# A change to a kernel

A Trainium2 kernel in raw Bass. Each change is traced through the code before it is run; then its result is given, and at the end why.

## The inputs

From the reference program:

~~~python
kernel_name = 'mk_prb_d2_jaxref_r8_5c1fb0'
~~~

The reference program's inputs, by name, type and shape:

~~~text
L0_attn_x: float32 [16, 256, 128]
L0_attn_q_w: float32 [128, 128]
L0_attn_q_b: float32 [128]
L0_attn_k_w: float32 [128, 128]
L0_attn_k_b: float32 [128]
L0_attn_v_w: float32 [128, 128]
L0_attn_v_b: float32 [128]
L0_attn_out_w: float32 [128, 128]
L0_attn_out_b: float32 [128]
L0_attn_proj: float32 [32, 8]
L0_attn_gamma: float32 [128]
L0_attn_beta: float32 [128]
L0_ffn_wqkv: float32 [2, 128, 1536]
L0_ffn_q_scale: float32 [2, 64]
L0_ffn_k_scale: float32 [2, 64]
L0_ffn_wo: float32 [2, 512, 128]
L0_ffn_ln_g: float32 [2, 128]
L0_ffn_ln_b: float32 [2, 128]
L0_ffn_w1: float32 [2, 128, 682]
L0_ffn_b1: float32 [2, 682]
L0_ffn_w2: float32 [2, 341, 128]
L0_ffn_b2: float32 [2, 128]
L1_attn_Wk: float32 [128, 128]
L1_attn_bk: float32 [128]
L1_attn_Wq: float32 [128, 128]
L1_attn_bq: float32 [128]
L1_attn_Wv: float32 [128, 128]
L1_attn_bv: float32 [128]
L1_attn_Wo: float32 [128, 128]
L1_attn_bo: float32 [128]
L1_ffn_Wr: float32 [128, 8]
L1_ffn_rb: float32 [8]
L1_ffn_W1: float32 [8, 128, 256]
L1_ffn_W2: float32 [8, 256, 128]
L1_ffn_W3: float32 [8, 128, 256]
L1_ffn_Ws1: float32 [128, 256]
L1_ffn_Ws2: float32 [256, 128]
L1_ffn_Ws3: float32 [128, 256]
~~~

## The kernel

This version passes the check below. Parts that the changes do not touch are left out, as marked.

~~~python
from contextlib import ExitStack
import numpy as np
import concourse.bass as bass
from concourse import mybir
ALU = mybir.AluOpType
ACT = mybir.ActivationFunctionType
AX = mybir.AxisListType
F32 = mybir.dt.float32
BF16 = mybir.dt.bfloat16
I32 = mybir.dt.int32
P = 128
BATCHES, SEQ, D = 16, 256, 128
G = 2
T = G * SEQ
TT = T // P
TURNS = BATCHES // G
FH, FD, FM = 16, 8, 32
LH, LD, WIN, DEPTH = 8, 64, 64, 2
INNER = LH * LD
HID = int(D * 4 * 2 / 3)
# ... lines 21 to 104 left out
def build(nc, w, x, out):
    with ExitStack() as ctx:
        def sb(name, shape, dt=F32):
            return ctx.enter_context(nc.sbuf_tensor(name, shape, dt))
        bank = [ctx.enter_context(nc.psum_tensor(f"bank{i}", [P, 512], F32)) for i in range(8)]
        sem = {n: ctx.enter_context(nc.semaphore(n)) for n in COUNTS}
# ... lines 111 to 114 left out
        x_in_sem = ctx.enter_context(nc.semaphore("x_loaded"))
        stored = ctx.enter_context(nc.semaphore("stored"))
        cleared = ctx.enter_context(nc.semaphore("values_cleared"))
        W = {}
# ... lines 119 to 133 left out
        phibias = sb("phibias", [P, 1])
        x_in = sb("x_in", [P, TT, D])
# ... lines 136 to 141 stand in the diff
        rs = sb("rs", [P, 64])
# ... lines 143 to 149 stand in the diff
        heads = sb("heads", [P, G, 2 * SEQ])
        res = sb("res", [P, TT, D])
        lsq = sb("lsq", [P, 2, T])
        lc = sb("lc", [P, 8, T])
        ls = sb("ls", [P, 2, T])
# ... lines 155 to 160 stand in the diff
        loT = mh
        xB = sb("xB", [P, T])
        cen = sb("cen", [P, T])
# ... lines 164 to 166 left out
        hid = fqs[:, 0:3, :]
        xn2T = sb("xn2T", [P, T])
        lsb = [ls[:, 0, :], ls[:, 1, :], cen[:], xn2T[:]]
        lrec = ls[:, :, 0:SEQ]
        aqk, arest = fqs[:, 0:2, :], fqs[:, 2:4, :]
# ... lines 172 to 179 left out
        PLACES = [[(w_, st_, g) for g in range(len(QPART)) for w_, (st_, at) in enumerate(((qst, QPART), (kst, KPART)))
                   if at[g] == level] for level in range(3)]
# ... lines 182 to 188 stand in the diff
        anmT = sb("anmT", [2 * AH, T], BF16)
        apr = [x[:, 4 + i, :] for x in (phi, lc) for i in range(4)]
# ... lines 191 to 203 left out
        RINGS = {"short": range(0, 6), "long": range(6, 8), "quad": range(0, 4), "norm": range(4, 8), "rows": [4, 7, 5, 6], "wide": [4, 5, 6, 0], "wide1": [4, 5, 7, 0],
                 "five": range(0, 5), "seven": [0, 1, 2, 3, 4, 7, 5], "acc": [6], "tail": [7, 5], "spare": [7]}
# ... lines 206 to 212 stand in the diff
        def job(name, k, freed_by, count, ahead=0):
            ring = ("quad", "wide", "quad", "wide1")[k // 4] if name == "loc_max" else "long" if (name, k) in LONG else RING_OF[name] if name in RING_OF else "short"
# ... lines 215 to 221 stand in the diff
                if quad % 4 == 0:
                    job("favor_pv", quad // 4, "favor_att", quad // 4 + 1)
# ... lines 224 to 231 left out
        for l in range(DEPTH):
# ... lines 233 to 252 left out
            for n in range(5):
# ... lines 254 to 259 left out
                if l == 1 and n == 3:
                    job("favor_out", 0, "favor_res", 1)
                if n >= 1:
                    job("loc_den", k - 1, "loc_rec", k)
                    job("loc_pv", k - 1, "loc_o", k)
# ... lines 265 to 276 left out
            else:
                job("glu_cen", 0, "glu_sq", 2)
                for c in range(3):
# ... lines 280 to 282 left out
                        job("glu_var", 1, "glu_var", 2)
# ... lines 284 to 289 stand in the diff
            job("att_qk", i, "att_qk", i + 1)
        job("att_v", 0, "att_v", 1)
# ... lines 292 to 315 left out
        job("att_nmT", 0, "att_nmT", 1)
        unit_jobs(EX)
        for b in range(G):
# ... lines 319 to 327 stand in the diff
        def counters(eng, it):
            def now(name, count):
                return COUNTS[name] * (it + 1) + count
            def prior(name, count=None):
# ... lines 332 to 338 stand in the diff
        @block.sync
        def _(sp):
            for n in COUNTS:
                sp.sem_inc(sem[n], COUNTS[n])
            sp.sem_inc(stored, 16)
            for n, ap in w.items():
                if n != "ones2":
                    sp.dma_start(W[n] if n in ("rotary", "block8", "projT") else W[n][:], ap).then_inc(loaded, 16)
# ... lines 347 to 352 stand in the diff
                    sp.dma_start(kst[r0:r0 + 2, :, :], w["ones2"].rearrange("a (h t) -> a h t", h=AH // 2)).then_inc(
                        sem["stack_in"], 16)
                for level, ready in enumerate(("att_part1", "att_part2", "att_part3")):
                    sp.wait_ge(sem[ready], now(ready, 1))
                    for w_, st_, g in PLACES[level]:
                        for odd in range(2):
# ... lines 359 to 368 stand in the diff
                for odd in range(2):
                    r0 = 64 * odd + STACK
                    sp.dma_start(qst[r0:r0 + 2, :, :], dnm.rearrange("a (h o) t -> o a h t", o=2)[odd]).then_inc(
                        sem["nm_in"], 16)
                dst = out[it]
                sp.wait_ge(sem["result"], now("result", 1))
                sp.dma_start(dst, res[:]).then_inc(stored, 16)
            sp.wait_ge(stored, 16 * (TURNS + 1))
        N_LOADS = len(W)
        @block.gpsimd
        def _(pool):
            pool.wait_ge(loaded, 16 * N_LOADS)
            nc.gpsimd.memset(hT[:], 0.0).then_inc(started, 1)
# ... lines 382 to 390 left out
            for it in range(TURNS):
                now, prior, freed = counters(pool, it)
                def rotate(l):
                    for p, (qk, g) in enumerate(PAIRS):
                        m, c = 4 * l + p, 4 * qk + 2 * g
                        pool.wait_ge(sem["loc_c"], now("loc_c", 2 * m + 2))
                        nc.gpsimd.tensor_tensor(lc[:, c, :], lc[:, c, :], lsb[2 * (m % 2)],
                                                ALU.subtract).then_inc(sem["loc_rot"], 1)
                        nc.gpsimd.tensor_tensor(lc[:, c + 1, :], lc[:, c + 1, :], lsb[2 * (m % 2) + 1],
                                                ALU.add).then_inc(sem["loc_rot"], 1)
# ... lines 401 to 403 left out
                rows = lambda i: W["rows"][:, i, :].unsqueeze(1).broadcast_to([P, TT, D])
                nc.gpsimd.tensor_tensor(res[:], res[:], rows(2), ALU.mult).then_inc(sem["pool_step"], 1)
                pool.wait_ge(sem["pool_step"], now("pool_step", 1))
                nc.gpsimd.tensor_tensor(res[:], res[:], rows(3), ALU.add).then_inc(sem["pool_step"], 1)
                pool.wait_ge(sem["pool_step"], now("pool_step", 2))
                pool.wait_ge(sem["x_kept"], now("x_kept", 1))
                nc.gpsimd.tensor_tensor(x1[:], x1[:], res[:], ALU.add).then_inc(sem["favor_done"], 1)
                pool.wait_ge(sem["att_part2"], now("att_part2", 1))
                nc.gpsimd.tensor_tensor(parts[:, :, 2, :], arest, parts[:, :, 1, :],
                                        ALU.subtract).then_inc(sem["att_part3"], 1)
                for q in range(1, EX + 1):
# ... lines 415 to 417 left out
                    nc.gpsimd.tensor_tensor(xw[q % 2], xn2T[:], wide_w[q % 2], ALU.mult).then_inc(sem["moe_xw"], 1)
        @block.tensor
        def _(pe):
# ... lines 421 to 437 left out
            def transpose4(o, src, name):
                for j in range(TT):
                    last = nc.tensor.transpose(o[:, j * P:(j + 1) * P], src[:, j, :], I[:])
                last.then_inc(sem[name], 1)
            def turn_input(it):
                now, prior, freed = counters(pe, it)
                pe.wait_ge(*freed("xnT"))
                pe.wait_ge(sem["xn"], now("xn", 1))
                transpose4(bank_of("xnT"), xn, "xnT_ps")
            def favor_queries(it):
                now, prior, freed = counters(pe, it)
                pe.wait_ge(sem["xnT"], now("xnT", 1))
                for i in range(2):
                    pe.wait_ge(*freed("favor_qk", i))
                    o = bank_of("favor_qk", i)
                    mm(o[:], W["fw"][:, i, :], xnT[:], start=True, stop=True).then_inc(sem["favor_qk_ps"], 1)
            def favor_values(it):
                now, prior, freed = counters(pe, it)
                pe.wait_ge(*freed("favor_v"))
# ... lines 457 to 461 left out
            def att_project(it, b):
                now, prior, freed = counters(pe, it)
# ... lines 464 to 474 left out
            for it in range(TURNS):
                now, prior, freed = counters(pe, it)
# ... lines 477 to 502 left out
                def favor_pv(quad):
                    b, c = divmod(quad, 4)
                    if c == 0:
                        pe.wait_ge(*freed("favor_pv", b))
                        pe.wait_ge(sem["favor_v"], now("favor_v", 1))
# ... lines 508 to 525 left out
                def favor_project():
                    pe.wait_ge(*freed("favor_out"))
                    o = bank_of("favor_out")
# ... lines 529 to 534 left out
                                      start=(side == 0), stop=(side == 1))
                    last.then_inc(sem["favor_out_ps"], 1)
                for l in range(DEPTH):
                    h = hT[:, :, 0:SEQ]
                    pe.wait_ge(sem["hT"], now("hT", 2 * (l + 1)))
                    def sums(g):
                        if g == 0:
                            pe.wait_ge(*freed("loc_ss", l))
                        pe.wait_ge(sem["loc_sq"], now("loc_sq", 8 * l + 4 * g + 4))
                        for qk in range(2):
# ... lines 545 to 554 left out
                               start=True, stop=True).then_inc(sem["loc_raw_ps"], 1)
# ... lines 556 to 561 left out
                    def values(j):
                        pe.wait_ge(*freed("loc_v", TT * l + j))
                        b, t = divmod(j, 2)
                        mm(bank_of("loc_v", TT * l + j)[:], hT[:, b, t * P:(t + 1) * P],
# ... lines 566 to 593 left out
                    for g in range(2):
# ... lines 595 to 600 left out
                        for bt in range(TT):
                            b, t = divmod(bt, 2)
                            q0, c0 = b * SEQ + t * P, bt * P
                            for ab in range(2):
                                c = 2 * g + ab
                                for u in range(1 + t):
                                    k0, m = (b * SEQ + (u + 1) * WIN, WIN) if t else (q0, P)
                                    for i in range(4):
                                        r = slice(32 * i, 32 * i + 32)
                                        ins = mm(bank_of("loc_max", k + i)[u * WIN:u * WIN + m, c0:c0 + P],
                                                 lc[r, c, q0 + u * WIN:q0 + u * WIN + m], lc[r, 4 + c, k0:k0 + P],
                                                 start=False, stop=(ab == 1), skip_group_check=True)
                                        if bt == TT - 1 and ab == 1 and u == 1:
                                            ins.then_inc(sem["loc_max_ps"], 1)
                        if g == 0:
                            favor_heads(l, "nmT")
                    def maxima_rows(g):
                        pe.wait_ge(*freed("loc_nmT", 2 * l + g))
# ... lines 619 to 626 left out
                    def loc_sT(k):
# ... lines 628 to 642 left out
                        if k % 2 == 0:
                            pe.wait_ge(sem["loc_nmT"], now("loc_nmT", 2 * l + g + 1))
                        for kt, (c0, q0, nq) in enumerate(spans):
                            for i in range(4):
                                r = slice(32 * i, 32 * i + 32)
                                ins = mm(bank_of("loc_sT", 4 * k + i)[:, c0:c0 + nq], W["nmrow"][r, 0, :],
                                         lnmT[r, g, t + q0:t + q0 + nq], start=False, stop=True, skip_group_check=True)
                                if kt == 1:
                                    ins.then_inc(sem["loc_sT_ps"], 1)
                    def loc_pv(k):
# ... lines 653 to 662 left out
                        pe.wait_ge(*freed("loc_pv", k))
# ... lines 664 to 671 left out
                        last.then_inc(sem["loc_pv"], 1)
# ... lines 673 to 692 left out
                    if l == 0:
# ... lines 694 to 707 left out
                        pe.wait_ge(sem["glu_rs"], now("glu_rs", l + 1))
# ... lines 709 to 714 left out
                        for c, (r0, m) in enumerate(HC):
                            pe.wait_ge(*freed("glu_g", 3 * l + c))
                            o = bank_of("glu_g", 3 * l + c)
                            mm(o[0:m, :], w1s[:, l, HID + r0:HID + r0 + m], cen[:], start=True, stop=True).then_inc(sem["glu_g_ps"], 1)
                            pe.wait_ge(*freed("glu_a", 3 * l + c))
                            o = bank_of("glu_a", 3 * l + c)
                            mm(o[0:m, :], w1s[:, l, r0:r0 + m], cen[:], start=True, stop=True).then_inc(sem["glu_a_ps"], 1)
                    else:
# ... lines 723 to 728 left out
                        for c, (r0, m) in enumerate(HC):
# ... lines 730 to 743 left out
                            if c == 1:
                                pe.wait_ge(*freed("glu_rb", 1))
                                o = bank_of("glu_rb", 1)
                                pe.wait_ge(sem["glu_rs"], now("glu_rs", 2))
                                for j in range(TT):
                                    last = mm(o[:, j * P:(j + 1) * P], rs[:, j:j + 1].broadcast_to([P, P]), I[:],
# ... lines 750 to 757 left out
                    else:
                        for j in range(TT):
                            mm(o[:, j * P:(j + 1) * P], xB[:, j * P:(j + 1) * P], I[:], start=(j == 0), stop=False,
# ... lines 761 to 764 left out
                                last = mm(o[:, j * P:(j + 1) * P], hid[0:m, c, j * P:(j + 1) * P],
                                          W["w2"][0:m, 1, c, :], start=False, stop=(c == 2), skip_group_check=True)
# ... lines 767 to 776 stand in the diff
                for j in range(TT):
                    last = mm(o[:, j * EX:(j + 1) * EX], xn2T[:, j * P:(j + 1) * P], W["wr"][:],
# ... lines 779 to 784 left out
                pe.wait_ge(*freed("att_v"))
                o = bank_of("att_v")
# ... lines 787 to 819 left out
                def att_max(pair):
# ... lines 821 to 824 left out
                    for qt in range(2):
                        for odd in range(2):
                            o = bank_of("att_max", 2 * pair + odd)
                            r = slice(64 * odd, 64 * odd + STACK)
                            ins = mm(o[:, qt * SEQ:(qt + 1) * SEQ], qst[r, hh, t + qt * P:t + qt * P + P],
                                     kst[r, hh, t:t + SEQ], start=True, stop=True)
                            if qt == 1:
                                ins.then_inc(sem["att_max_ps"], 1)
# ... lines 833 to 862 left out
                pe.wait_ge(*freed("att_nmT"))
# ... lines 864 to 873 left out
                def att_sT(pair):
                    b, hh = divmod(pair, AH // 2)
                    t = b * SEQ
                    for odd in range(2):
                        pe.wait_ge(*freed("att_sT", 2 * pair + odd))
                    for kt in range(2):
                        for odd in range(2):
                            o = bank_of("att_sT", 2 * pair + odd)
                            r = slice(64 * odd, 64 * odd + STACK + 2)
                            ins = mm(o[:, kt * SEQ:(kt + 1) * SEQ], kst[r, hh, t + kt * P:t + kt * P + P],
                                     qst[r, hh, t:t + SEQ], start=True, stop=True)
                            if kt == 1:
                                ins.then_inc(sem["att_sT_ps"], 1)
                def att_pv(quad):
                    b, i = divmod(quad, 4)
                    if i == 0:
                        pe.wait_ge(*freed("att_pv", b))
                        pe.wait_ge(sem["att_v"], now("att_v", 1))
                    o = bank_of("att_pv", b)
                    pe.wait_ge(sem["att_p"], now("att_p", 4 * quad + 4))
# ... lines 894 to 904 left out
                for pair in range(G * AH // 2 + 2):
                    if pair < G * AH // 2:
                        att_sT(pair)
                    if pair >= 2 and pair % 2 == 1:
# ... lines 909 to 919 stand in the diff
                else:
                    att_project(it, 1)
        @block.scalar
        def _(act):
# ... lines 924 to 926 left out
            def shifted(src, name, k):
                A(hT[0:64, :, 0:SEQ], src[0:64, :].rearrange("p (b t) -> p b t", b=G), ACT.Copy).then_inc(sem[name], 1)
                A(hT[64:P, :, 1:SEQ + 1], src[64:P, :].rearrange("p (b t) -> p b t", b=G), ACT.Copy).then_inc(sem[name], 1)
# ... lines 930 to 946 stand in the diff
                    for c in range(8):
# ... lines 948 to 952 left out
                        if l == 0 and c % 4 == 1:
                            if c == 1:
                                act.wait_ge(sem["att_pv"], prior("att_pv"))
                            else:
                                act.wait_ge(x_in_sem, it * 16 + 16)
                                act.wait_ge(sem["result"], prior("result"))
                                A(x1[:], x_in[:], ACT.Copy).then_inc(sem["x_kept"], 1)
# ... lines 960 to 965 left out
                    for j in range(TT):
                        n = TT * l + j
                        act.wait_ge(sem["loc_v_ps"], now("loc_v_ps", n + 1))
                        if l:
                            act.wait_ge(sem["loc_pv"], now("loc_pv", 4))
                        A(lv[:, j, :], bank_of("loc_v", n)[:], ACT.Copy).then_inc(sem["loc_v"], 1)
# ... lines 972 to 974 left out
                    if l == 0:
                        act.wait_ge(sem["final_ps"], prior("final_ps"))
                    A(heads[:, l, :], bank_of("favor_pv", l)[:], ACT.Copy).then_inc(sem["favor_sums"], 1)
                    for k in range(16 * l, 16 * l + 16):
                        if k % 8 == 0:
                            g = k // 8 % 2
                            act.wait_ge(sem["loc_nmT_ps"], now("loc_nmT_ps", 2 * l + g + 1))
                            A(lnmT[:, g, :], bank_of("loc_nmT", 2 * l + g)[:, 0:256].bitcast(BF16), ACT.Copy).then_inc(
                                sem["loc_nmT"], 1)
                        act.wait_ge(sem["loc_sT_ps"], now("loc_sT_ps", k + 1))
                        if k >= 8:
                            act.wait_ge(sem["loc_pv"], now("loc_pv", k // 4 - 1))
                        A(lp[k % 8], bank_of("loc_sT", k)[:, 0:LSPAN], ACT.Exp).then_inc(sem["loc_p"], 1)
                    for b in range(G):
                        t = slice(b * SEQ, (b + 1) * SEQ)
                        act.wait_ge(sem["loc_x"], now("loc_x", 2 * l + b + 1))
                        A(hT[0:64, b, 0:SEQ], xB[0:64, t], ACT.Copy).then_inc(sem["glu_h"], 1)
                        A(hT[64:P, b, 1:SEQ + 1], xB[64:P, t], ACT.Copy).then_inc(sem["glu_h"], 1)
                    if l == 0:
                        act.wait_ge(sem["glu_cen"], now("glu_cen", l + 1))
                        A(csq, cen[:], ACT.Square).then_inc(sem["glu_sq"], 1)
# ... lines 996 to 1002 left out
                    else:
# ... lines 1004 to 1006 left out
                        A(cen[:], bank_of("glu_rb", 1)[:], ACT.Copy).then_inc(sem["glu_gain"], 1)
# ... lines 1008 to 1010 left out
                              bias=b1s[0:m, 7 + 2 * c:8 + 2 * c]).then_inc(sem["glu_gate"], 1)
# ... lines 1012 to 1017 stand in the diff
                    act.wait_ge(sem["att_qk_ps"], now("att_qk_ps", i + 1))
# ... lines 1019 to 1021 left out
                act.wait_ge(sem["stack_in"], prior("stack_in"))
# ... lines 1023 to 1039 left out
                act.wait_ge(sem["route_T_ps"], now("route_T_ps", 1))
                A(wT, bank_of("route_T")[0:3 * EX, 0:256].bitcast(BF16), ACT.Copy).then_inc(sem["route_T"], 1)
# ... lines 1042 to 1047 stand in the diff
                        act.wait_ge(sem["att_nmT_ps"], now("att_nmT_ps", 1))
                        act.wait_ge(sem["nm_out"], prior("nm_out"))
                        A(anmT[:], bank_of("att_nmT")[0:2 * AH, 0:256].bitcast(BF16), ACT.Copy).then_inc(sem["att_nmT"], 1)
                for k in range(G * AH):
# ... lines 1052 to 1054 left out
                    A(apr[k % 8], bank_of("att_sT", k)[:], ACT.Exp).then_inc(sem["att_p"], 1)
                    if k == 21:
                        act.wait_ge(sem["att_pv"], now("att_pv", 4))
                        act.wait_ge(sem["favor_out_ps"], now("favor_out_ps", 1))
# ... lines 1059 to 1066 stand in the diff
            dve.wait_ge(loaded, 16 * N_LOADS)
            dve.wait_ge(started, 9)
            done = [0]
            def made(ins):
                done[0] += 1
                ins.then_inc(prep, 1)
# ... lines 1073 to 1078 left out
            for l in range(DEPTH):
                for qk in range(2):
                    for i, (trig, half) in enumerate(((0, 0), (1, 1), (0, 1), (1, 0))):
                        ins = V.tensor_scalar(rot[:, l, qk, i, :], W["rotary"][:, 2 * qk + trig, :],
                                              W["cols"][:, 2 + 4 * l + 2 * qk + half:3 + 4 * l + 2 * qk + half],
                                              None, ALU.mult)
                    made(ins)
# ... lines 1086 to 1090 left out
            made(V.tensor_tensor(b1s[:, :], bank[0][:, 0:12], W["b1"][:], ALU.add))
            assert done[0] == 12, done
            V.tensor_tensor(W["rows"][:, 3, :], W["rows"][:, 3, :], W["rows"][:, 6, :], ALU.add)
            made(V.memset(mv[:], 1.0))
            dve.wait_ge(prep_ps, 3)
            for g in range(2):
                ins = V.tensor_copy(w1s[:, 1, g * HID:(g + 1) * HID], bank[1 + g][:, 0:HID])
            made(ins)
            step = [0]
            def link(ins):
                step[0] += 1
                ins.then_inc(sem["vec_step"], 1)
                dve.wait_ge(sem["vec_step"], COUNTS["vec_step"] + step[0])
            def rsqrt(n):
                a, y, t = ra[:, 0:n], rs[:, 0:n], rt[:, 0:n]
                link(V.tensor_scalar(y.bitcast(I32), a.bitcast(I32), -0.5, 0x5F3759DF, ALU.mult, ALU.add))
                link(V.scalar_tensor_tensor(t, a, -0.1875, y, ALU.mult, ALU.mult))
                link(V.tensor_tensor(t, t, y, ALU.mult))
                link(V.scalar_tensor_tensor(y, t, 0.5625, y, ALU.add, ALU.mult))
                link(V.scalar_tensor_tensor(t, a, 64.0 / 9.0, y, ALU.mult, ALU.mult))
                link(V.tensor_tensor(t, t, y, ALU.mult))
                link(V.scalar_tensor_tensor(t, t, -10.0 / 3.0, t, ALU.add, ALU.mult))
                return V.scalar_tensor_tensor(y, t, 5.0, y, ALU.add, ALU.mult)
            def moments(src):
                for j in range(TT):
                    ins = V.bn_stats(st[:, j, :], src[:, j, :])
                link(ins)
                V.tensor_copy(rt[:, 0:1], W["ident"][:, 0:1])
                for j in range(TT):
                    ins = V.bn_aggr(mv[:, j, :], st[:, j, :])
                link(ins)
            def scale(src, dst, at):
                for j in range(TT):
                    ins = V.tensor_scalar(dst[:, j, :], src[:, j, :], mv[:, j, 0:1], rs[:, at + j:at + j + 1],
                                          ALU.subtract, ALU.mult)
                return ins
            def norm(src, dst, eps):
                moments(src)
                link(V.tensor_scalar(ra[:, 0:TT], mv[:, :, 1], eps, None, ALU.add))
                link(rsqrt(TT))
# ... lines 1131 to 1148 stand in the diff
                    share = ftm[:].rearrange("p t d -> p (t d)")
                    dve.wait_ge(sem["favor_den"], now("favor_den", b + 1))
                    link(V.reciprocal(share, bank_of("favor_pv", b)[:]))
# ... lines 1152 to 1161 left out
                for l in range(DEPTH):
                    for p, (qk, g) in enumerate(PAIRS):
# ... lines 1164 to 1168 left out
                        dve.wait_ge(sem["loc_raw_ps"], now("loc_raw_ps", 2 * m + 1))
                        if p == 0:
                            if l:
                                dve.wait_ge(sem["loc_sT_ps"], now("loc_sT_ps", 16))
                            else:
                                dve.wait_ge(sem["att_pv"], prior("att_pv"))
# ... lines 1175 to 1178 left out
                        dve.wait_ge(sem["loc_raw_ps"], now("loc_raw_ps", 2 * m + 2))
                        V.tensor_tensor(part[0], raw[1], tab(1), ALU.mult)
                        V.tensor_tensor(v3(lc[:, c + 1, :]), raw[1], tab(2), ALU.mult).then_inc(sem["loc_c"], 1)
                        if m == 0:
# ... lines 1183 to 1185 left out
                            dve.wait_ge(sem["att_pv"], prior("att_pv"))
                            for j in range(TT):
                                z = avz[:, j, :, :].rearrange("p h e -> p (h e)")
                                for i in range(4):
                                    ins = V.tensor_tensor(
# ... lines 1191 to 1193 left out
                            ins.then_inc(sem["favor_v"], 1)
                    dve.wait_ge(sem["loc_sum_ps"], now("loc_sum_ps", l + 1))
                    V.tensor_scalar(ra[:, 0:64], bank_of("loc_sum", l)[:, 0:64], 1e-24, None, ALU.max).then_inc(sem["loc_sum"], 1)
# ... lines 1197 to 1203 left out
                    V.tensor_tensor(lr3[:, :, 2, :], rest, lr3[:, :, 1, :], ALU.subtract).then_inc(sem["loc_rs"], 1)
# ... lines 1205 to 1213 left out
                    for g in range(2):
# ... lines 1215 to 1222 left out
                        link(V.tensor_scalar(hi, mx, -1.0, None, ALU.mult))
                        V.scalar_tensor_tensor(lo, mx, -1.0, hi, ALU.mult, ALU.subtract).then_inc(sem["loc_nm"], 1)
                    favor_out(l)
                    for n in range(4):
# ... lines 1227 to 1231 left out
                        dve.wait_ge(sem["loc_pv"], now("loc_pv", k + 1))
                        V.tensor_tensor(loT[:, 2 * g:2 * g + 2, b * SEQ:(b + 1) * SEQ],
                                        bank_of("loc_pv", k)[:].rearrange("p (a t) -> p a t", a=2),
                                        lrec[:, k % 2, :].unsqueeze(1).broadcast_to([P, 2, SEQ]),
                                        ALU.mult).then_inc(sem["loc_o"], 1)
                        if k == 5:
                            dve.wait_ge(sem["favor_out_ps"], now("favor_out_ps", 1))
                            dve.wait_ge(stored, it * 16 + 16)
                            V.tensor_tensor(res[:], bank_of("favor_out")[:].rearrange("p (t d) -> p t d", t=TT), xn[:],
# ... lines 1241 to 1246 stand in the diff
                        V.tensor_tensor(xB[:, t], bank_of("loc_wo", n)[:, 0:SEQ], (xB if l else xnT)[:, t],
                                        ALU.add).then_inc(sem["loc_x"], 1)
                    if l == 0:
                        dve.wait_ge(sem["glu_mean_ps"], now("glu_mean_ps", l + 1))
                        dve.wait_ge(sem["glu_h"], now("glu_h", 4))
                        V.tensor_tensor(cen[:].rearrange("p (b t) -> p b t", b=G), hT[:, :, 0:SEQ],
                                              bank_of("glu_mean", l)[:].rearrange("p (b t) -> p b t", b=G),
                                              ALU.subtract).then_inc(sem["glu_cen"], 1)
                    favor_heads(l, "mean")
# ... lines 1256 to 1265 stand in the diff
                        scale(res, res, TT).then_inc(sem["favor_norm"], 1)
                    if l == 0:
                        dve.wait_ge(sem["glu_rb_ps"], now("glu_rb_ps", l + 1))
                        V.tensor_tensor(cen[:], cen[:], bank_of("glu_rb", l)[:], ALU.mult).then_inc(sem["glu_hn"], 1)
                        favor_heads(l, "gain")
                        for c, (r0, m) in enumerate(HC):
# ... lines 1272 to 1274 left out
                            V.scalar_tensor_tensor(hid[0:m, c, :], bank_of("glu_a", n)[0:m, :],
                                                         b1s[0:m, 6 * l + 2 * c:6 * l + 2 * c + 1],
                                                         gate[0:m, n % 2, :], ALU.add, ALU.mult).then_inc(sem["glu_hid"], 1)
                    else:
                        dve.wait_ge(sem["glu_gain"], now("glu_gain", 1))
                        def scaled_g(c):
                            m = HC[c][1]
                            dve.wait_ge(sem["glu_g_ps"], now("glu_g_ps", 4 + c))
                            V.tensor_tensor(glu_gates[c][0:m, :], bank_of("glu_g", 3 + c)[0:m, :], cen[0:m, :],
                                            ALU.mult).then_inc(sem["glu_gs"], 1)
                        def scaled_a(c):
                            m = HC[c][1]
                            dve.wait_ge(sem["glu_a_ps"], now("glu_a_ps", 4 + c))
                            V.tensor_tensor(hid[0:m, c, :], bank_of("glu_a", 3 + c)[0:m, :], cen[0:m, :],
                                            ALU.mult).then_inc(sem["glu_as"], 1)
                        def hidden(c):
# ... lines 1291 to 1293 left out
                            V.scalar_tensor_tensor(hid[0:m, c, :], hid[0:m, c, :], b1s[0:m, 6 + 2 * c:7 + 2 * c],
                                                   glu_gates[c][0:m, :], ALU.add, ALU.mult).then_inc(sem["glu_hid"], 1)
# ... lines 1296 to 1305 left out
                    if l == 0:
                        V.scalar_tensor_tensor(xB[:], bank_of("glu_out", 0)[:], W["cols"][:, 12:13], xB[:],
                                               ALU.add, ALU.add).then_inc(sem["glu_x"], 1)
# ... lines 1309 to 1315 stand in the diff
                rank = W["rank"][:].unsqueeze(1).broadcast_to([P, TT, EX])
# ... lines 1317 to 1320 left out
                link(V.tensor_tensor(choice, logits, W["rb"][:].unsqueeze(1).broadcast_to([P, TT, EX]), ALU.add))
                for hot in (one, two):
                    link(V.tensor_reduce(rsm[:, 0, :], choice, AX.X, ALU.max))
                    link(V.tensor_tensor(tmp, choice, wide(rsm[:, 0, :]), ALU.is_equal))
                    link(V.tensor_tensor(tmp, tmp, rank, ALU.mult))
                    link(V.tensor_reduce(rsm[:, 1, :], tmp, AX.X, ALU.max))
                    link(V.tensor_tensor(hot, rank, wide(rsm[:, 1, :]), ALU.is_equal))
                    if hot is one:
                        link(V.scalar_tensor_tensor(choice, one, -3e38, choice, ALU.mult, ALU.add))
                for i, hot in enumerate((one, two)):
                    link(V.tensor_tensor(tmp, hot, logits, ALU.mult))
                    link(V.tensor_reduce(rsm[:, 6 + i, :], tmp, AX.X, ALU.add))
                link(V.tensor_tensor(rsm[:, 0, :], rsm[:, 6, :], rsm[:, 7, :], ALU.max))
                V.tensor_tensor(rsm[:, 2, :], rsm[:, 6, :], rsm[:, 0, :], ALU.subtract)
                V.tensor_tensor(rsm[:, 3, :], rsm[:, 7, :], rsm[:, 0, :], ALU.subtract).then_inc(sem["route_d"], 1)
                dve.wait_ge(sem["att_v_ps"], now("att_v_ps", 1))
                for j in range(TT):
                    z = avz[:, j, :, :].rearrange("p h e -> p (h e)")
                    for i in range(4):
                        ins = V.tensor_tensor(
# ... lines 1341 to 1343 left out
                ins.then_inc(sem["att_v"], 1)
                dve.wait_ge(sem["att_part1"], now("att_part1", 1))
                V.tensor_tensor(arest, aqk, parts[:, :, 0, :], ALU.subtract).then_inc(sem["att_rest"], 1)
# ... lines 1347 to 1359 left out
                V.tensor_tensor(wf3[:, :, 2, :], rest, wf3[:, :, 1, :], ALU.subtract).then_inc(sem["route_w"], 1)
# ... lines 1361 to 1369 left out
                V.tensor_tensor(x1[:], x1[:], by_row(5), ALU.add).then_inc(sem["moe_base"], 1)
# ... lines 1371 to 1384 left out
                link(V.tensor_scalar(anm[:, :, 0, :], amx[:], -1.0, None, ALU.mult))
# ... lines 1386 to 1393 stand in the diff
                    if b:
# ... lines 1395 to 1398 left out
                if it + 1 == TURNS:
# ... lines 1400 to 1471 left out
~~~

## The check

Each version is built for the chip and then run in the instruction-level simulator with its race detector on. The run must end, and the outputs must be finite and agree with the reference within bounds. A version can fail by a data race, a semaphore race, a deadlock, NaN or inf, wrong values, a read of memory that it has not written, or a refusal by the build. The simulator fills memory that was never written with NaN and refuses most reads of bytes that still belong to an earlier tile. The race detector takes semaphore waits and drains, with what follows from them, as order. Queue order serves between TensorE's matmuls and transposes, except in the row-tile case below; on another engine it does not order a compute instruction's write after an earlier compute instruction's read, whatever the distance. It also counts as data races, when nothing orders them, two engines on one PSUM bank and 32-partition quadrant, reads included; two matmuls from different row tiles of one tiling mode into one bank and quadrant; and two Pool instructions in which different Q7 cores both read or both write the same 16 partitions, the cores being counted from each operand's start partition. A wait on an engine's compute instruction covers its earlier compute instructions. Most reads of SBUF or PSUM bytes last written under another tensor's name are refused, padding included.

## Change 1, to the kernel above

~~~diff
--- before.py
+++ after.py
@@ -136,6 +136,9 @@
         x1 = sb("x1", [P, TT, D])
         st = sb("st", [P, TT, 6])
         mv = sb("mv", [P, TT, 2])
+        st_in = sb("st_in", [P, TT, 6])
+        mv_in = sb("mv_in", [P, TT, 2])
+        rs_in = sb("rs_in", [P, TT])
         xn = sb("xn", [P, TT, D])
         xnT = sb("xnT", [P, T])
         hT = sb("hT", [P, G, SEQ + 1])
@@ -143,7 +146,6 @@
         ra = sb("ra", [P, 64])
         rt = sb("rt", [P, 64])
         fqs = sb("fqs", [P, 4, T])
-        fqk, fsq = fqs[:, 0:2, :], fqs[:, 2:4, :]
         phi = sb("phi", [P, 8, T])
         fp = sb("fp", [P, 4, 384])
         ftm = sb("ftm", [P, TT, D])
@@ -155,6 +157,7 @@
         lr3 = sb("lr3", [P, TT, 8, 16], BF16)
         lrT = sb("lrT", [48, T], BF16)
         lv = sb("lv", [P, TT, INNER])
+        fqk, fsq = lv[:, 0:2, :], lv[:, 2:4, :]
         lmx = sb("lmx", [P, TT, 4, 2])
         lnm = sb("lnm", [P, 2, TT, 4, 32], BF16)
         lnmT = sb("lnmT", [P, 2, T], BF16)
@@ -182,7 +185,7 @@
         wf3 = sb("wf3", [P, TT, 3, EX], BF16)
         wT = lrT[0:3 * EX, :]
         wide_w = [lsq[:, 0, :], lsq[:, 1, :]]
-        xw = [xnT[:], xB[:]]
+        xw = [cen[:], xB[:]]
         avz = sb("avz", [P, TT, AH, 32])
         amx = sb("amx", [P, TT, AH])
         anm = sb("anm", [P, TT, 2, AH], BF16)
@@ -206,7 +209,7 @@
         RING_OF = {"favor_pv": "long", "att_pv": "tail", "loc_ss": "long",
                    "loc_sT": "quad", "loc_wo": "quad", "loc_den": "norm", "final": "acc",
                    "route_T": "seven", "moe_g": "seven", "moe_w": "seven", "moe_u": "seven", "att_max": "seven",
-                   "att_nmT": "seven", "xnT": "five", "favor_qk": "five", "favor_v": "spare", "att_v": "acc", "att_sT": "five", "loc_pv": "norm", "loc_nmT": "rows", "favor_out": "norm"}
+                   "att_nmT": "seven", "favor_v": "spare", "att_v": "acc", "att_sT": "five", "loc_pv": "norm", "loc_nmT": "rows", "favor_out": "norm"}
         turns_of = {n: 0 for n in RINGS}
         LONG = [("glu_var", 1), ("glu_rb", 1)]
         last_in, first_in, AT = {}, {}, {}
@@ -215,7 +218,7 @@
             i = RINGS[ring][turns_of[ring] % len(RINGS[ring])]
             turns_of[ring] += 1
             AT[name, k] = (i, last_in[i] if i in last_in else None, ahead)
-            last_in[i] = (freed_by, count, ahead)
+            last_in[i] = (freed_by, count, ahead, last_in[i] if i in last_in else None)
         def favor_jobs(*slot):
             if slot in FAVOR_AT:
                 quad = FAVOR_AT[slot]
@@ -284,6 +287,9 @@
                     if c == 1:
                         job("glu_rb", 1, "glu_gain", 1)
             job("glu_out", l, "x1" if l else "glu_x", 1)
+        job("xnT", 0, "hT", 2, ahead=1)
+        for i in range(2):
+            job("favor_qk", i, "favor_qk", i + 1, ahead=1)
         job("xn2T", 0, "xn2T", 1)
         job("route", 0, "route_l", 1)
         for i in range(2):
@@ -319,9 +325,6 @@
             job("att_pv", b, "att_o", b + 1)
             for h in range(AH):
                 job("att_sT", b * AH + h, "att_p", b * AH + h + 1)
-        job("xnT", 0, "hT", 2, ahead=1)
-        for i in range(2):
-            job("favor_qk", i, "favor_qk", i + 1, ahead=1)
         job("favor_v", 0, "favor_v", 1, ahead=1)
         def bank_of(name, k=0):
             return bank[AT[name, k][0]]
@@ -332,7 +335,9 @@
                 return COUNTS[name] * it + (COUNTS[name] if count is None else count)
             def freed(name, k=0):
                 i, before, ahead = AT[name, k]
-                by, count, turn = before if before else last_in[i]
+                by, count, turn, held = before if before else last_in[i]
+                if turn and before and it + 1 == TURNS and not ahead:
+                    by, count, turn, held = held
                 turn += it - ahead - (0 if before else 1)
                 return sem[by], max(COUNTS[by] * (turn + 1) + count, 1)
             return now, prior, freed
@@ -347,6 +352,10 @@
             sp.dma_start(x_in[:], x[0]).then_inc(x_in_sem, 16)
             for it in range(TURNS):
                 now, prior, freed = counters(sp, it)
+                if it + 1 < TURNS:
+                    sp.wait_ge(sem["x_kept"], now("x_kept", 1))
+                    sp.wait_ge(sem["xn"], now("xn", 1))
+                    sp.dma_start(x_in[:], x[it + 1]).then_inc(x_in_sem, 16)
                 sp.wait_ge(sem["loc_sT_ps"], now("loc_sT_ps", 32))
                 for odd in range(2):
                     r0 = 64 * odd + STACK
@@ -359,10 +368,6 @@
                             r0 = 64 * odd + AD * g
                             sp.dma_start(st_[r0:r0 + AD, :, :],
                                          parts[64 * odd:64 * odd + 64, w_, level, :]).then_inc(sem["stack_in"], 16)
-                if it + 1 < TURNS:
-                    sp.wait_ge(sem["x_kept"], now("x_kept", 1))
-                    sp.wait_ge(sem["xn"], now("xn", 1))
-                    sp.dma_start(x_in[:], x[it + 1]).then_inc(x_in_sem, 16)
                 sp.wait_ge(sem["att_nmT"], now("att_nmT", 1))
                 sp.dma_start(dnm.rearrange("a h t -> (a h) t"), anmT[:]).then_inc(sem["nm_out"], 16)
                 sp.wait_ge(sem["nm_out"], now("nm_out", 16))
@@ -767,10 +772,13 @@
                     last.then_inc(sem["glu_out_ps"], 1)
                     if l == 0:
                         favor_heads(l, "out")
+                if it + 1 < TURNS:
+                    turn_input(it + 1)
+                    favor_queries(it + 1)
                 pe.wait_ge(*freed("xn2T"))
                 o = bank_of("xn2T")
                 pe.wait_ge(sem["xn2"], now("xn2", 1))
-                transpose4(o, xn, "xn2T_ps")
+                transpose4(o, ftm, "xn2T_ps")
                 pe.wait_ge(sem["xn2T"], now("xn2T", 1))
                 pe.wait_ge(*freed("route"))
                 o = bank_of("route")
@@ -909,11 +917,7 @@
                         att_pv((pair - 3) // 2)
                     if pair == 12:
                         att_den(0)
-                if it + 1 < TURNS:
-                    turn_input(it + 1)
                 att_project(it, 0)
-                if it + 1 < TURNS:
-                    favor_queries(it + 1)
                 att_den(1)
                 if it + 1 < TURNS:
                     favor_values(it + 1)
@@ -930,17 +934,19 @@
             def turn_input(it):
                 now, prior, freed = counters(act, it)
                 act.wait_ge(sem["xnT_ps"], now("xnT_ps", 1))
-                act.wait_ge(sem["x1"], prior("x1"))
                 A(xnT[:], bank_of("xnT")[:], ACT.Copy).then_inc(sem["xnT"], 1)
                 shifted(bank_of("xnT"), "hT", 0)
                 for i in range(2):
                     act.wait_ge(sem["favor_qk_ps"], now("favor_qk_ps", i + 1))
                     A(fqk[:, i, :], bank_of("favor_qk", i)[:], ACT.Identity, bias=fbias[:, i:i + 1],
                             scale=FD ** -0.5).then_inc(sem["favor_qk"], 1)
+            def query_squares(it):
+                now, prior, freed = counters(act, it)
                 for i in range(2):
                     act.wait_ge(sem["favor_qk"], now("favor_qk", i + 1))
                     A(fsq[:, i, :], fqk[:, i, :], ACT.Square).then_inc(sem["favor_sq"], 1)
             turn_input(0)
+            query_squares(0)
             for it in range(TURNS):
                 now, prior, freed = counters(act, it)
                 for l in range(DEPTH):
@@ -1012,6 +1018,8 @@
                     if l == 0:
                         act.wait_ge(sem["glu_x"], now("glu_x", 1))
                         shifted(xB, "hT", 2)
+                if it + 1 < TURNS:
+                    turn_input(it + 1)
                 act.wait_ge(sem["xn2T_ps"], now("xn2T_ps", 1))
                 A(xn2T[:], bank_of("xn2T")[:], ACT.Copy).then_inc(sem["xn2T"], 1)
                 for i in range(2):
@@ -1042,6 +1050,8 @@
                 widen(1)
                 gates(1)
                 for q in range(2, EX + 1):
+                    if q == 3 and it + 1 < TURNS:
+                        query_squares(it + 1)
                     widen(q)
                     gates(q)
                     if q == EX:
@@ -1059,8 +1069,6 @@
                         A(heads[:, 0, :], bank_of("att_pv", 0)[:], ACT.Copy).then_inc(sem["att_sums"], 1)
                 act.wait_ge(sem["att_pv"], now("att_pv", 8))
                 A(heads[:, 1, :], bank_of("att_pv", 1)[:], ACT.Copy).then_inc(sem["att_sums"], 1)
-                if it + 1 < TURNS:
-                    turn_input(it + 1)
         @block.vector
         def _(dve):
             V = nc.vector
@@ -1131,18 +1139,35 @@
                 return scale(src, dst, 0)
             def by_row(i):
                 return W["rows"][:, i, :].unsqueeze(1).broadcast_to([P, TT, D])
-            def turn_input(it):
+            def input_moments(it):
+                dve.wait_ge(x_in_sem, it * 16 + 16)
+                for j in range(TT):
+                    ins = V.bn_stats(st_in[:, j, :], x_in[:, j, :])
+                link(ins)
+                V.tensor_copy(rt[:, 0:1], W["ident"][:, 0:1])
+                for j in range(TT):
+                    ins = V.bn_aggr(mv_in[:, j, :], st_in[:, j, :])
+                link(ins)
+                link(V.tensor_scalar(ra[:, TT:2 * TT], mv_in[:, :, 1], 1e-5, None, ALU.add))
+            def input_root():
+                link(V.tensor_copy(rs_in[:], rs[:, TT:2 * TT]))
+            def input_scale(it):
                 now, prior, freed = counters(dve, it)
-                dve.wait_ge(x_in_sem, it * 16 + 16)
-                dve.wait_ge(sem["xn2T_ps"], prior("xn2T_ps"))
-                norm(x_in, xn, 1e-5).then_inc(sem["xn"], 1)
+                for j in range(TT):
+                    ins = V.tensor_scalar(xn[:, j, :], x_in[:, j, :], mv_in[:, j, 0:1], rs_in[:, j:j + 1],
+                                          ALU.subtract, ALU.mult)
+                ins.then_inc(sem["xn"], 1)
             def turn_output(it):
                 now, prior, freed = counters(dve, it)
                 dve.wait_ge(sem["final_ps"], now("final_ps", 1))
                 dve.wait_ge(sem["moe_base"], now("moe_base", 1))
                 V.tensor_tensor(res[:], x1[:], bank_of("final")[:].rearrange("p (t d) -> p t d", t=TT),
                                       ALU.add).then_inc(sem["result"], 1)
-            turn_input(0)
+            link(V.memset(ra[:, 0:TT], 1.0))
+            input_moments(0)
+            link(rsqrt(2 * TT))
+            input_root()
+            input_scale(0)
             for it in range(TURNS):
                 now, prior, freed = counters(dve, it)
                 def favor_out(b):
@@ -1241,6 +1266,8 @@
                                                   ALU.add).then_inc(sem["favor_res"], 1)
                             dve.wait_ge(sem["favor_res"], now("favor_res", 1))
                             link(V.tensor_tensor(res[:], res[:], by_row(1), ALU.add))
+                            if it + 1 < TURNS:
+                                input_scale(it + 1)
                     for b in range(G):
                         n, t = 2 * l + b, slice(b * SEQ, (b + 1) * SEQ)
                         dve.wait_ge(sem["loc_wo_ps"], now("loc_wo_ps", n + 1))
@@ -1256,10 +1283,15 @@
                     if l:
                         moments(res)
                         link(V.tensor_scalar(ra[:, TT:2 * TT], mv[:, :, 1], 1e-6, None, ALU.add))
+                    elif it + 1 < TURNS:
+                        input_moments(it + 1)
                     dve.wait_ge(sem["glu_var_ps"], now("glu_var_ps", l + 1))
                     V.tensor_scalar(ra[:, 0:TT], bank_of("glu_var", l)[:, 0:TT], 1e-5, None, ALU.add).then_inc(sem["glu_var"], 1)
                     dve.wait_ge(sem["glu_var"], now("glu_var", l + 1))
-                    rsqrt(TT * (1 + l)).then_inc(sem["glu_rs"], 1)
+                    rsqrt(2 * TT).then_inc(sem["glu_rs"], 1)
+                    if l == 0:
+                        dve.wait_ge(sem["glu_rs"], now("glu_rs", 1))
+                        input_root()
                     favor_heads(l, "var")
                     if l:
                         dve.wait_ge(sem["glu_rs"], now("glu_rs", 2))
@@ -1309,7 +1341,7 @@
                 dve.wait_ge(sem["favor_done"], now("favor_done", 1))
                 V.tensor_tensor(x1[:], x1[:], bank_of("glu_out", 1)[:].rearrange("p (t d) -> p t d", t=TT), ALU.add).then_inc(sem["x1"], 1)
                 dve.wait_ge(sem["x1"], now("x1", 1))
-                norm(x1, xn, 1e-5).then_inc(sem["xn2"], 1)
+                norm(x1, ftm, 1e-5).then_inc(sem["xn2"], 1)
                 dve.wait_ge(sem["route_ps"], now("route_ps", 1))
                 R = [route[:, i, :].rearrange("p (t e) -> p t e", t=TT) for i in range(10)]
                 wide = lambda a: a.unsqueeze(2).broadcast_to([P, TT, EX])
@@ -1386,8 +1418,6 @@
                 V.scalar_tensor_tensor(anm[:, :, 1, :], amx[:], -1.0, anm[:, :, 0, :], ALU.mult,
                                        ALU.subtract).then_inc(sem["att_nm"], 1)
                 expert_hidden(EX)
-                if it + 1 < TURNS:
-                    turn_input(it + 1)
                 for b in range(G):
                     share = ftm[:].rearrange("p t d -> p (t d)")
                     dve.wait_ge(sem["att_den"], now("att_den", b + 1))
~~~

### Trace

1. Hunks in order.
- New tensors `st_in`, `mv_in`, `rs_in`.
- `fqk, fsq` move from `fqs` to `lv[:, 0:2, :]`, `lv[:, 2:4, :]`.
- `xw[0]` becomes `cen` instead of `xnT`.
- Jobs `xnT` and `favor_qk` leave ring "five" for "short" (banks 0 to 5) and stand after `glu_out`, with `ahead=1`.
- `last_in` gains a fourth field, which `freed` uses in the last turn.
- SP: the `x_in` load moves to the top of the turn.
- PE: `turn_input(it+1)` and `favor_queries(it+1)` follow the layer loop; the second transpose reads `ftm`.
- ACT: `turn_input(it+1)` follows the layer loop without the `x1` wait; squares go to q == 3.
- DVE: the input norm splits into moments (layer 0), a shared root, and a scale at k == 5; the second norm writes `ftm`.

2. Space and shapes. The new rows take 96 + 32 + 16 bytes per partition, so growth is small. `lv` is [128, 4, 512] and T = 512, so `fqk` is [128, 2, 512] as before, all F32. Both views carry the name `lv`, so no foreign name is read.

3. Ring arithmetic, middle turn. `counters(pe, it+1)` gives `freed("xnT")` with ahead = 1 and an ordinary predecessor: turn = 0 + (it+1) - 1 = it, a job of the current turn. In prologue turn 0 the result is -1, so the count is `COUNTS*0 + count`, met by SP's initial `sem_inc`. A successor of `xnT` later in turn it gets turn = 1 + it, that is hT >= COUNTS*(it+2) + 2. ACT reaches that inside turn it by `shifted(bank_of("xnT"), "hT", 0)`. All three ACT reads of that bank precede or are the second increment.

4. Ring arithmetic, last turn. The ahead jobs never run at it = 7. Would a successor wait for ever? The test `turn and before and it + 1 == TURNS and not ahead` swaps in `held`, the predecessor of the ahead job. The three ahead jobs take three consecutive banks of a six-bank ring, so none holds another of the three, and earlier layer jobs occupy those banks. `favor_v` is ahead itself and called with it = 7 only in turn 6, where it must not swap; `not ahead` sees to that. A first job with `before` None whose bank ends in `favor_v` keeps turn = 1 + it - 1 = it, which was executed in the preceding turn.

5. Could PE wait in a circle? PE order is `glu_out` 1, `xnT`, `favor_qk` 0 and 1, `xn2T`, the same as the job order. The PE transposes need `xn`, which DVE issues at k == 5 of layer 1, before the layer-1 `loc_wo` additions. `favor_queries` needs `xnT` from ACT, whose `turn_input(it+1)` stands directly after its layer loop and waits only on `xnT_ps` and `favor_qk_ps`. DVE's `x1` needs `favor_done`, which does not need `turn_input(it+1)` on PE or ACT. No cycle shows.

6. `x_in`. SP loads x[it+1] after `x_kept` (ACT's read) and `xn` of turn it (DVE's scale). In turn it+1 the next load waits for COUNTS["xn"]*(it+2) + 1, which is the scale issued during turn it at k == 5. That covers the earlier moments too. DVE's `input_moments(it+1)` waits x_in_sem >= 16*(it+2), full increments of one load at a time, since the second load waits for consumers of the first. ACT's wait for 16*(it+1) cannot be filled by a later load, which follows `x_kept`. Does the moment wait block DVE before `x_kept`? ACT issues `x_kept` at c == 5 of layer 0, ahead of the attention and GLU stages that DVE has already passed. The previous turn's `result` must precede it; the line placing `turn_output` is left out, but the same `x_kept` wait stood before.

7. The DVE chain. `link` waits after the last `bn_stats`, so the dummy write to `rt` comes after any earlier reader. The `bn_aggr` writes are linked, then `ra[:, 4:8]` is linked. `rsqrt(2*TT)` reads columns 0 to 7. In the prologue columns 0 to 3 come from the memset. At it = 7, layer 0, columns 4 to 7 come from `ra[:, 0:64]` of `loc_sum`, clamped at 1e-24: written and finite. `input_root` follows `wait_ge(sem["glu_rs"], now("glu_rs", 1))`, so the root has landed before the copy. `link` uses an absolute step, so more links need no new count.

8. Overwrite of `xn` at k == 5. Its readers this turn are the PE transposes and the DVE addition for `res`. DVE waited for `favor_out_ps`, later on PE than the transposes, and for `favor_res`. Then `xn` is transposed for the next turn and `ftm` serves the second norm, so the two do not meet.

9. `ftm`. `share` is the same tensor, read by favor work on DVE before. `norm(x1, ftm, ...)` first runs linked moments, whose waits cover those reads. PE's transposes read it after `xn2`. The next write, `share` in attention, follows `att_den`, incremented later on PE. Closed.

10. `xnT` and `hT` written early by ACT. The removed `x1` wait had tied this to the end of layer 1. What remains: `xnT_ps` is incremented on PE after `glu_out` 1, so PE reads of `hT`, `xnT` and `lv` in turn it are covered. DVE's `xnT` read in layer 0 is covered by ACT's `loc_x` wait; DVE's `hT` read for `glu_cen` by ACT's `glu_cen` wait. `xw` no longer uses `xnT`, so `favor_values(it+1)` finds it intact at the end of the turn.

11. `cen` as `xw[0]`, first at q = 2. Its last DVE reads (`scaled_g`, `scaled_a`) precede `x1`, `xn2`, `xn2T_ps`, `xn2T`, on which the Pool product depends through its data. In the next turn DVE writes `cen` as `lsb[2]` after `att_pv` prior, with `expert_hidden(EX)` behind it on DVE; PE's last expert read lies before that.

12. `lv` as `fqk`/`fsq`. It is written after PE's `loc_pv` reads, by step 10. `query_squares` waits on `favor_qk`. In turn it+1 ACT writes `lv[:, j, :]` after `loc_v_ps`; PE must have read `fqk` and `fsq` by then. The feature matmuls lie in left-out lines. The printed ACT loop, with its `att_pv` wait at c == 1 guarding `phi`, suggests that the features are consumed before the values. Whether `lv` or `hT` has another alias during the expert phase is left out as well.

13. Prologue banks: the new ring may place `xnT` on bank 5 or on a preparation bank. PE waits for `xn`, issued by DVE after its copies from banks 0 to 2. Any ACT reads of preparation banks would stand in left-out lines.

14. Weighing: no printed line gives a fault. The riskiest new access is ACT's early write of `lv`, `xnT` and `hT`; `act.wait_ge(sem["xnT_ps"], now("xnT_ps", 1))` closes it towards PE. What remains is a possible race in the unseen lines on `lv`. The forecast is a pass.

Verdict before the run: it passes the check (chance of passing: 77 in 100).

### Result

The version failed with a data race.

~~~text
PsumBankConflict: PSUM bank conflict (core 0): Activation READ(bank0) and the earlier PE WRITE(bank0) both use PSUM bank 0, partitions 0-31, and nothing orders them: the earlier instruction is PE instruction #25 and engine Activation is only synchronized with PE instructions through #20.
Prior Instruction I-1012 :  PE Matmult wait:S[att_p]>=31 out=[dt.float32@bank0_set:[[512, 128], [1, 512]]] in=[dt.float32@hT_set:[[514, 128], [257, 2], [1, 256]], dt.float32@w_wqkv_set:[[3072, 128], [1, 128]]] start_tensor_calc=True stop_tensor_calc=True tile_size=(128, 128) tile_position=(0, 0)  update:S[loc_raw_ps]++1
Current Instruction I-14525 : ACT Activation wait:S[favor_qk_ps]>=4 out=[dt.float32@lv_set+512:[[2048, 128], [1, 512]]] in=[dt.float32@bank0_set:[[512, 128], [1, 512]], dt.float32@fbias_set+1:[[2, 128], [1, 1]], 0.3535533905932738, 0] func=ActivationFunctionType.Identity  update:S[favor_qk]++1
~~~

## Trying a fix

Activation's read is `favor_qk` 1 of prologue turn 0: its wait for 4 is 2 * (0 + 1) + 2. PE instruction #25 is a `loc_raw` write to bank 0, and Activation is synchronized with PE only through #20. That write's `att_p` wait for 31 comes from `freed`: without a predecessor it takes the bank's last job, now `att_sT`, at turn -1, so 32 * 0 + 31 lies under SP's initial 32. Moving the `xnT` and `favor_qk` jobs before the attention jobs set this off: middle turns have `att_sT` between, the prologue has not. Turn 0 must wait for `favor_qk` 2. Placed in `favor_queries(0)`, one wait also covers ACT's earlier reads of `xnT` and `favor_qk` 0, whose banks get the same empty wait from `freed`. `favor_v` still stands last and needs nothing.

~~~diff
--- before.py
+++ after.py
@@ -457,4 +457,6 @@
                     o = bank_of("favor_qk", i)
                     mm(o[:], W["fw"][:, i, :], xnT[:], start=True, stop=True).then_inc(sem["favor_qk_ps"], 1)
+                if it == 0:
+                    pe.wait_ge(sem["favor_qk"], now("favor_qk", 2))
             def favor_values(it):
                 now, prior, freed = counters(pe, it)
~~~

PE passes the wait for `favor_qk` >= 4 only after ACT's three kinds of bank read, so the first `loc_raw` is ordered behind them. ACT needs only the `xnT` and `favor_qk` matmuls, already issued, so no circle arises; apart from SP's initial `sem_inc`, all increments come from ACT in order. Call 0 serves only the prologue. The remaining risk is a second fault in left-out lines, likely an alias of `lv` or `ftm`. A pass is more likely than not. Chance of passing: 72 in 100.

The patched version produced NaN or inf.

~~~text
NonfiniteError: rs has 276 nan elements, 26.953125%
~~~

### A second try, on top of the first

The bank conflict is not reported again; a second fault, which it hid, now shows. The message's 276 at 26.953125% make 1024 elements: 128 partitions by the 8 columns of `rsqrt(2 * TT)`. A negative `ra` below about 0.93 in magnitude gives `y` NaN bits in the integer guess, first met as `rs`. Variances plus epsilon are positive, so `ra[:, 4:8]` must be stale and signed. At `it` = 7 in layer 0 `input_moments` is skipped, and the change widened the root from `TT`. Between the `loc_sum` clamp and there, left-out lines likely reuse `ra` for the signed `rest`; 276 of 512 stale elements fit. Step 7 wrongly took the clamp as surviving. The last turn needs only `TT` columns and no `input_root`, as there is no next input.

~~~diff
--- before.py
+++ after.py
@@ -1291,6 +1291,6 @@
                     V.tensor_scalar(ra[:, 0:TT], bank_of("glu_var", l)[:, 0:TT], 1e-5, None, ALU.add).then_inc(sem["glu_var"], 1)
                     dve.wait_ge(sem["glu_var"], now("glu_var", l + 1))
-                    rsqrt(2 * TT).then_inc(sem["glu_rs"], 1)
-                    if l == 0:
+                    rsqrt(2 * TT if l or it + 1 < TURNS else TT).then_inc(sem["glu_rs"], 1)
+                    if l == 0 and it + 1 < TURNS:
                         dve.wait_ge(sem["glu_rs"], now("glu_rs", 1))
                         input_root()
~~~

In the last turn layer 0 takes the root of columns 0 to 3 only, which `glu_var` wrote, as before the change; layer 1 and the other turns keep both halves freshly written. `rs_in` has no reader after `it` = 6, so skipping the copy loses nothing. `link` counts steps absolutely, so one step less is harmless. What remains is a fault later in turn 7, such as the `held` bank arithmetic, which recounts well. Chance of passing: 86 in 100.

The patched version passed the check.

The runs confirm both hunks together: the bank conflict, then the NaN, are gone; the first hunk alone did not pass, the second alone was not run, and the patched version was not run on a chip. It cures both faults; the added wait acts in the prologue alone. A turn-0 fallback in `freed` would be another way (not run). "The last turn needs only `TT` columns" holds for layer 0; layer 1 keeps `2 * TT`. The reuse of `ra` for `rest`, and with it what overwrote the clamped values, is a guess at left-out lines; the run shows only that the wider root in layer 0 of the last turn made the NaN. On the printed lines that NaN goes no further than scratch and `rs_in`, which is not read again, so the second hunk removes a NaN that the check refuses and that no printed line carries to an output.

## Why change 1 failed

Two engines on one PSUM bank and quadrant need an order between them. The rule is in the check and in the Trainium skill's PSUM page, which reports PE write against ScalarE read there as a hardware error with wrong data. In the passing kernel these jobs stood last among users of "five", so the fallback was their own entry (`hT` for `xnT`, else `favor_qk`) with turn 1, a real wait.

The second rule: where a guard drops a producer in the last turn, its consumer must be dropped too or be left with a valid input. Before the change, layer 0 took `rsqrt(TT * (1 + l))`, which read only what `glu_var` had written.

A chip is exposed to harm from the bank conflict too (not run): `loc_raw` could also overwrite `favor_qk` 1 before Activation reads it.

The trace in hindsight. Step 4 went wrong. It tested a first job with `before` None only for a bank that "ends in `favor_v`", and left every other fallback untested. Step 3 had already worked out the wait that is "met by SP's initial `sem_inc`", but applied it to the prologue's own `freed("xnT")`, where the empty wait is harmless, and not to the turn-0 user that follows the prologue.

Step 13 looked backwards from the prologue banks, at preparation use, and never forwards to the next writer. Step 10 covered PE reads before ACT writes, but not ACT's bank reads before PE writes.

Step 7 saw that the last turn leaves columns 4 to 7 to an older writer, but called them "written and finite" without allowing for a later writer in the left-out lines.

Step 14 therefore named a different access, ACT's early write of `lv`, `xnT` and `hT`, as the riskiest. Its "no printed line gives a fault" was false: the moved jobs, `freed` and the `att_sT` job are all printed, though the `loc_raw` job is among the lines left out. The patched version leaves that early write as it was, and it passes.

To carry over. When a job that a prologue also runs moves earlier in a wrap-around bank list, compute for turn 0 which entry each bank's first user falls back to. If its wait is met by the initial counts, find another wait that orders it after the prologue's last reader of that bank. Check the last turn as well: where a guard skips a producer, its consumer must be skipped too or given a valid input.
